# A change to a kernel

A Trainium2 kernel in raw Bass. Each change is traced through the code before it is run; then its result is given, and at the end why.

## The inputs

From the reference program:

~~~python
kernel_name = 'mk_metaformer_d2_conv_nchw128_r2_4f5443'
~~~

The reference program's inputs, by name, type and shape:

~~~text
x: float32 [16, 64, 36, 100]
L0_conv_w_d: float32 [64, 64, 1, 9]
L0_conv_w_u: float32 [64, 64, 1, 9]
L0_conv_w_r: float32 [64, 64, 9, 1]
L0_conv_w_l: float32 [64, 64, 9, 1]
L0_ffn_gate_w: float32 [32, 64]
L0_ffn_gate_b: float32 [32]
L0_ffn_weight1: float32 [32, 65, 256]
L0_ffn_weight2: float32 [32, 257, 64]
L1_conv_w_d: float32 [64, 64, 1, 9]
L1_conv_w_u: float32 [64, 64, 1, 9]
L1_conv_w_r: float32 [64, 64, 9, 1]
L1_conv_w_l: float32 [64, 64, 9, 1]
L1_ffn_W: float32 [64, 64]
L1_ffn_V: float32 [64, 64]
L1_ffn_gamma: float32 [64]
L1_ffn_beta: float32 [64]
~~~

## The kernel

This version passes the check below.

~~~python
import concourse.bass as bass
from concourse import mybir
from contextlib import ExitStack
B, C, H, W = 16, 64, 36, 100
HB = B // 2
S = H * W
HP, WP = H // 2, W // 2
SLOT = S // 2
HALF = (HB + 1) * SLOT
KT = 9
OFFS = (0, -2, -1, 1, 2)
NO = len(OFFS)
CH_ROWS = 4
CH = CH_ROWS * W
NCH = H // CH_ROWS
RING = 3
E, D1, HID, D2, TOPK = 32, C + 1, 256, 257, 8
NG = 4
TC = 120
NTC = S // TC
SEG = 30
BODY = 4
EPS_C, EPS_T, EPS_BN = 1e-6, 1e-5, 1e-5
def metaformer(nc, x, conv_w, gate_w, gate_b, weight1, weight2, rnn_w, rnn_v, gamma, beta, out, t_dram, x1_dram, x2_dram):
    fp32 = mybir.dt.float32
    ALU = mybir.AluOpType
    ACT = mybir.ActivationFunctionType
    ds = bass.ds
    with ExitStack() as ctx:
        def sb(name, shape):
            return ctx.enter_context(nc.sbuf_tensor(name, shape, fp32))
        def sem(name):
            return ctx.enter_context(nc.semaphore(name))
        img = sb("img", [128, 2 * HALF])
        xl = sb("xl", [128, 2 * S])
        ring = sb("ring", [128, RING * CH])
        sq = sb("sq", [128, 2 * CH])
        rstd = sb("rstd", [128, CH])
        pick = sb("pick", [128, 254])
        spread = sb("spread", [128, 5 * 128])
        taps = sb("taps", [128, 4 * NO * 128])
        tt = sb("tt", [TC, 2 * 384])
        pooled = sb("pooled", [D1, B * E])
        ident = sb("ident", [128, 128])
        centre = sb("centre", [128, 128])
        average = sq[:, 0:128]
        gate = sb("gate", [128, 2 * 128])
        gbias = sb("gbias", [128, 1])
        top8 = sb("top8", [128, TOPK])
        stat = sb("stat", [128, 8])
        lhg = sb("lhg", [128, 2 * 128])
        graw = sb("graw", [E, C])
        vt = sb("vt", [65, 64])
        wraw_r = sb("wraw_r", [64, 128])
        wbd = sb("wbd", [128, 128])
        gb = sb("gb", [64, 2])
        bns = sb("bns", [128, NG * 2 * NCH * 6])
        bnm = sb("bnm", [128, 16])
        fold = sb("fold", [128, 128])
        warm = sb("warm", [1, 1])
        eps = sb("eps", [128, 5])
        ones = sb("ones", [1, B])
        PS = [ctx.enter_context(nc.psum_tensor(f"ps{i}", [128, 512], fp32)) for i in range(8)]
        def half(buf, h):
            return buf[h * 64:(h + 1) * 64]
        wraw = xl[:, 0:2 * C * KT]
        wt = xl[0:64, 2 * C * KT:2 * C * KT + 2 * KT * 128].rearrange("p (a k s o) -> p a k s o", a=2, k=KT, s=2)
        hidden = xl[:, S + 1024:S + 2048]
        outt = xl[0:64, S + 2048:S + 2560]
        yb = xl[0:65, 0:BODY * SEG * B].rearrange("p (s b t) -> p s b t", s=BODY, b=B)
        x2b = xl[0:64, 1920:3840].rearrange("p (b t) -> p b t", b=B)
        ob = xl[0:64, 3840:5760].rearrange("p (b t) -> p b t", b=B)
        wsc = [xl[:, 5760 + h * 64:5824 + h * 64] for h in range(2)]
        wrow = xl[0:64, 5888:5952]
        slots = img[:, :].rearrange("p (z b t) -> p z b t", z=2, b=HB + 1)
        lh = slots[:, 0, 1, 0:2 * NG * 128]
        def w1_at(e):
            z, b = [(0, 1), (0, 3), (0, 5), (0, 7), (0, 8)][e // 7]
            return slots[0:D1, z, b, (e % 7) * HID:(e % 7 + 1) * HID]
        def w2_at(c, e):
            return slots[:, 1, 1 + 2 * (2 * c + e // 16), (e % 16) * C:(e % 16 + 1) * C]
        def b2_at(e, n=1):
            if e < 16:
                return slots[0:1, 1, 8, e * C:(e + n) * C]
            return xl[0:1, S + 2560 + (e - 16) * C:S + 2560 + (e - 16 + n) * C]
        setup_dma, consts, gate_t, gate_ready = sem("setup_dma"), sem("consts"), sem("gate_t"), sem("gate_ready")
        centre_ready, pick_ready, spread_ready = sem("centre_ready"), sem("pick_ready"), sem("spread_ready")
        wdma, wtr, wcp, taps_ready = ([sem(f"{n}{l}") for l in range(2)] for n in ("wdma", "wtr", "wcp", "taps_ready"))
        class Norm:
            def __init__(self, n):
                self.loaded = [sem(f"{n}_loaded{r}") for r in range(RING)]
                self.stored = [sem(f"{n}_stored{r}") for r in range(RING)]
                self.copied = sem(f"{n}_copied")
                self.summed = sem(f"{n}_summed")
                self.centred = sem(f"{n}_centred")
                self.squared = sem(f"{n}_squared")
                self.var = sem(f"{n}_var")
                self.kept = sem(f"{n}_kept")
                self.std = sem(f"{n}_std")
                self.rstd = sem(f"{n}_rstd")
                self.spread = sem(f"{n}_spread")
                self.normed = sem(f"{n}_normed")
                self.mixed = sem(f"{n}_mixed")
                self.taken = sem(f"{n}_taken")
        ln = [Norm(f"ln{i}") for i in range(4)]
        state = [[sem(f"state{l}_{h}") for h in range(2)] for l in range(2)]
        conv = [[sem(f"conv{l}_{h}") for h in range(2)] for l in range(2)]
        relaid = [[sem(f"relaid{l}_{h}") for h in range(2)] for l in range(2)]
        top_max, top_found, exp_done, replaced, exp0_done, prob_diff, prob_ready = (
            sem(n) for n in ("top_max", "top_found", "exp_done", "replaced", "exp0_done", "prob_diff", "prob_ready"))
        prob_saved = sem("prob_saved")
        transposed, pool_mm, pool_read = sem("transposed"), sem("pool_mm"), sem("pool_read")
        tt_ready = [sem(f"tt_ready{j}") for j in range(2)]
        ew_dma, hid_mm, hid_act, eo_mm, outt_ready, lh_zero, lh_tr, lh_ready, lhg_ready = (
            sem(n) for n in ("ew_dma", "hid_mm", "hid_act", "eo_mm", "outt_ready", "lh_zero", "lh_tr", "lh_ready", "lhg_ready"))
        rdma, rnn_t, rnn_w_ready, bn_pe, bn_dve, bn_step, rnn_ready = (
            sem(n) for n in ("rdma", "rnn_t", "rnn_w_ready", "bn_pe", "bn_dve", "bn_step", "rnn_ready"))
        bn_std = sem("bn_std")
        pool_done = sem("pool_done")
        passed = sem("passed")
        step_mm, step_y, seg_done, x2_in, added, out_st = (
            sem(n) for n in ("step_mm", "step_y", "seg_done", "x2_in", "added", "out_st"))
        STEPS = [H - 1, H - 2, W - 1, W - 2]
        LINES0 = [1, H, 2 * H - 1, 2 * H + W - 2]
        STEPS0 = [0, H - 1, 2 * H - 3, 2 * H + W - 4]
        LINES = 2 * H + 2 * W - 4
        assert LINES == LINES0[3] + STEPS[3]
        def nat(t):
            v = t if len(t.shape) == 3 else t.rearrange("b c h w -> b c (h w)")
            return [v[h * HB:(h + 1) * HB].rearrange("b c t -> c b t") for h in range(2)]
        def nat_all(t):
            return t.rearrange("b c t -> c b t")
        def rows_view(p, h):
            return img[p[0]:p[1], h * HALF:(h + 1) * HALF].rearrange("p (b r j) -> p b r j", r=H, j=WP)
        def cols_view(p, h):
            return img[p[0]:p[1], h * HALF:(h + 1) * HALF].rearrange("p (b r j) -> p b r j", r=W, j=HP)
        LOW, HIGH, ALL = (0, 64), (64, 128), (0, 128)
        SIDE = (LOW, HIGH)
        def shape_of(k):
            rows = k < 2
            view, n, pairs = (rows_view, H, WP) if rows else (cols_view, W, HP)
            if k % 2 == 0:
                return view, int(rows), (lambda s: s), (lambda s: s + 1), pairs
            return view, int(rows), (lambda s: s * -1 + (n - 1)), (lambda s: s * -1 + (n - 2)), pairs
        SRC = [nat(x), nat(x), nat(t_dram), nat(x1_dram)]
        DST = [None, nat(t_dram), nat(x1_dram), nat(x2_dram)]
        EPS = [EPS_C, EPS_T, EPS_C, EPS_T]
        N2 = 2 * NCH
        PER = N2 // RING
        def unit(i, g, v):
            return 2 * g + v if i != 2 else g * -2 + (HB - 1 - v)
        def stat_rows(n):
            return n % 4, 2 * (n // 4)
        def token_pieces(k):
            a, b = k * CH, (k + 1) * CH
            if b <= SLOT:
                return [(0, 0, a, CH)]
            if a >= SLOT:
                return [(0, 1, a - SLOT, CH)]
            return [(0, 0, a, SLOT - a), (SLOT - a, 1, 0, b - SLOT)]
        def slot_tokens(z, b, a, m):
            return slots[:, z, ds(b, 1), a:a + m].rearrange("p b t -> p (b t)")
        def whole(b):
            return slots[:, :, ds(b, 1), :].rearrange("p z b t -> p z (b t)")
        spare = slots[:, :, HB, :]
        def own(eng):
            eng.sem_inc(passed, 1)
        NIT = S // (BODY * SEG)
        HIT = NIT // 2
        block = ctx.enter_context(nc.Block())
        def sp_norm(sp, i):
            st = ln[i]
            with sp.Fori(0, NG) as g:
                units = [sp.snap(unit(i, g, v)) for v in range(2)]
                def load(n):
                    v, k, r = n // NCH, n % NCH, n % RING
                    for h in range(2):
                        sp.dma_start(half(ring, h)[:, r * CH:(r + 1) * CH],
                                     SRC[i][h][:, ds(units[v], 1), k * CH:(k + 1) * CH].rearrange("c b t -> c (b t)")
                                     ).then_inc(st.loaded[r], 16)
                for n in range(RING - 1):
                    load(n)
                for n in range(N2):
                    v, k, r = n // NCH, n % NCH, n % RING
                    if DST[i] is not None:
                        sp.wait_ge(st.summed, g * N2 + (n + 1))
                        for h in range(2):
                            sp.dma_start(DST[i][h][:, ds(units[v], 1), k * CH:(k + 1) * CH].rearrange("c b t -> c (b t)"),
                                         half(ring, h)[:, r * CH:(r + 1) * CH]).then_inc(st.stored[r], 16)
                    m = n + RING - 1
                    if m < N2:
                        if n >= 1:
                            sp.wait_ge(st.centred, g * N2 + n)
                            if DST[i] is not None:
                                sp.wait_ge(st.stored[m % RING], 32 * (g * PER + ((n - 1) // RING + 1)))
                        load(m)
                sp.wait_ge(st.centred, g * N2 + N2)
                if DST[i] is not None:
                    for r in range(RING):
                        sp.wait_ge(st.stored[r], 32 * (g * PER + PER))
                own(sp)
        def sp_taps(sp, l):
            for q in range(4):
                sp.dma_start(half(wraw, q % 2)[:, (q // 2) * C * KT:(q // 2 + 1) * C * KT],
                             conv_w[4 * l + q].rearrange("o i a b -> o (i a b)")).then_inc(wdma[l], 16)
        @block.sync
        def _(sp):
            sp.dma_start(graw[:, :], gate_w).then_inc(setup_dma, 16)
            for q in range(4):
                sp.dma_start(gbias[q * E:(q + 1) * E, :], gate_b.rearrange("(e a) -> e a", a=1)).then_inc(setup_dma, 16)
            sp_taps(sp, 0)
            sp.dma_start(wraw_r[:, 0:64], rnn_w).then_inc(rdma, 16)
            sp.dma_start(wraw_r[:, 64:128], rnn_v).then_inc(rdma, 16)
            sp.dma_start(gb[:, 0:1], gamma.rearrange("(e a) -> e a", a=1)).then_inc(rdma, 16)
            sp.dma_start(gb[:, 1:2], beta.rearrange("(e a) -> e a", a=1)).then_inc(rdma, 16)
            sp_norm(sp, 0)
            sp_norm(sp, 1)
            sp.wait_ge(pool_read, NG)
            sp.wait_ge(prob_saved, NG)
            for e0 in range(0, E, 7):
                n = min(7, E - e0)
                z, b = [(0, 1), (0, 3), (0, 5), (0, 7), (0, 8)][e0 // 7]
                sp.dma_start(slots[0:D1, z, b, 0:n * HID].rearrange("p (e h) -> p e h", e=n),
                             weight1[e0:e0 + n].rearrange("e d h -> d e h")).then_inc(ew_dma, 16)
            for c in range(2):
                for e0 in (0, 16):
                    sp.dma_start(slots[:, 1, 1 + 2 * (2 * c + e0 // 16), 0:16 * C].rearrange("p (e o) -> p e o", e=16),
                                 weight2[e0:e0 + 16, c * 128:(c + 1) * 128, :].rearrange("e p o -> p e o")).then_inc(ew_dma, 16)
            for e0 in (0, 16):
                sp.dma_start(b2_at(e0, 16).rearrange("p (e o) -> p e o", e=16),
                             weight2[e0:e0 + 16, HID:D2, :].rearrange("e p o -> p e o")).then_inc(ew_dma, 16)
            sp_taps(sp, 1)
            sp_norm(sp, 2)
            sp_norm(sp, 3)
            sp.wait_ge(rnn_ready, 1)
            with sp.Fori(0, NIT) as i:
                sp.dma_start(x2b, nat_all(x2_dram)[:, :, ds(i * (BODY * SEG), BODY * SEG)]).then_inc(x2_in, 16)
                sp.wait_ge(added, i * BODY + 2 * BODY)
                sp.dma_start(nat_all(out.rearrange("b c h w -> b c (h w)"))[:, :, ds(i * (BODY * SEG), BODY * SEG)],
                             ob).then_inc(out_st, 16)
            sp.wait_ge(out_st, 16 * (NIT + 1))
        @block.gpsimd
        def _(pool):
            done = [0]
            def alone(ins):
                done[0] += 1
                ins.then_inc(pool_done, 1)
                pool.wait_ge(pool_done, done[0])
            for buf, value in ((ident, 0.0), (average, 0.0), (fold, 0.0), (gate, 0.0), (wbd, 0.0), (taps, 0.0), (ones, 1.0),
                               (pooled, 1.0)):
                alone(pool.memset(buf[:, :], value))
            for n, value in enumerate(EPS + [EPS_BN]):
                alone(pool.memset(eps[:, n:n + 1], value))
            for h in range(2):
                alone(pool.memset(half(average, h)[:, h * 64:(h + 1) * 64], 1.0 / C))
            for base in (0, 64, -64):
                alone(pool.affine_select(out=fold[:, :], in_=fold[:, :], compare_op=ALU.not_equal, fill=0.5, base=base,
                                         pattern=[[-1, 128]], channel_multiplier=1))
            pool.affine_select(out=ident[:, :], in_=ident[:, :], compare_op=ALU.not_equal, fill=1.0, base=0,
                               pattern=[[-1, 128]], channel_multiplier=1).then_inc(consts, 1)
            alone(pool.memset(pick[:, :], 0.0))
            for h in range(2):
                alone(pool.memset(half(pick, h)[:, 126 + h:127 + h], 1.0 / C))
            alone(pool.memset(spread[:, :], 0.0))
            pool.sem_inc(pick_ready, 1)
            for n in range(N2 + 2):
                for h in range(2):
                    q, p = stat_rows(n)
                    part = spread[:, p * 64 + h * 64:p * 64 + (h + 1) * 64]
                    alone(pool.affine_select(out=part, in_=part, compare_op=ALU.not_equal, fill=1.0, base=-(32 * q + p + h),
                                             pattern=[[0, 64]], channel_multiplier=1))
            pool.sem_inc(spread_ready, 1)
            with pool.Fori(0, NG) as g:
                pool.wait_ge(prob_ready, g + 1)
                own(pool)
                pool.tensor_copy(whole(2 * g), spare).then_inc(prob_saved, 1)
            pool.wait_ge(eo_mm, 1)
            pool.memset(lh, 0.0).then_inc(lh_zero, 1)
            pool.wait_ge(lh_ready, 1)
            pool.tensor_copy(lhg[:, :], lh[:, (NG - 1) * 256:NG * 256]).then_inc(lhg_ready, 1)
            with pool.Fori(0, NG - 1) as g:
                pool.wait_ge(ln[2].summed, g * N2 + N2)
                own(pool)
                pool.tensor_copy(lhg[:, :], lh[:, ds(g * -256 + (NG - 2) * 256, 256)]).then_inc(lhg_ready, 1)
        def pe_taps(pe, l):
            pe.wait_ge(wdma[l], 64)
            wk = wraw.rearrange("p (a i k) -> p a k i", a=2, k=KT)
            for a in range(2):
                for k in range(KT):
                    if a == 1 and k % 4 == 0:
                        pe.wait_ge(wcp[l], k // 4 + 1)
                    last = pe.transpose(PS[4 + k // 4][0:64, (k % 4) * 128:(k % 4 + 1) * 128], wk[:, a, k, :], ident[:, :])
                    if k % 4 == 3 or k == KT - 1:
                        last.then_inc(wtr[l], 1)
        def pe_norm(pe, i, before=None, after=None, ending=None):
            st = ln[i]
            with pe.Fori(0, NG) as g:
                for n in range(N2 + 2):
                    if n < N2:
                        r = n % RING
                        if before:
                            before(g, n)
                        if i == 0:
                            pe.wait_ge(st.loaded[r], 32 * (g * PER + (n // RING + 1)))
                        else:
                            pe.wait_ge(st.summed, g * N2 + (n + 1))
                        if n >= RING:
                            pe.wait_ge(st.kept, g * N2 + (n - RING + 1))
                        pe.matmul(PS[r][:, 0:CH], centre[:, :], ring[:, r * CH:(r + 1) * CH], start=True, stop=True
                                  ).then_inc(st.centred, 1)
                    if n >= 2:
                        m = n - 2
                        q, p = stat_rows(m)
                        c0 = 126 - 32 * q - p
                        pe.wait_ge(st.squared, g * N2 + (m + 1))
                        pe.matmul(PS[3][:, 0:CH], pick[:, c0:c0 + 128], sq[:, (m % 2) * CH:(m % 2 + 1) * CH],
                                  start=(m == 0), stop=(m == N2 - 1)).then_inc(st.var, 1)
                pe.wait_ge(st.rstd, g + 1)
                for n in range(N2 + 2):
                    if n < N2:
                        q, p = stat_rows(n)
                        if n >= RING:
                            pe.wait_ge(st.normed, g * N2 + (n - RING + 1))
                        pe.matmul(PS[n % RING][:, 0:CH], spread[32 * q:32 * q + 32, p * 64:p * 64 + 128],
                                  rstd[32 * q:32 * q + 32, :], start=True, stop=True).then_inc(st.spread, 1)
                    if n >= 2 and after:
                        after(g, n - 2)
                pe.wait_ge(st.normed, g * N2 + N2)
                if ending:
                    ending(g)
                own(pe)
        def pe_sweep(pe, l, k):
            view, s0, src, _, pairs = shape_of(k)
            with pe.Fori(0, STEPS[k]) as s:
                at = pe.snap(src(s))
                for h in range(2):
                    acc = PS[h][:, 0:HB * pairs].rearrange("p (b j) -> p b j", b=HB)
                    v = view(ALL, h)
                    pe.wait_ge(state[l][h], s + LINES0[k])
                    for n, d in enumerate(OFFS):
                        lo, hi = max(0, -d), min(pairs, pairs - d)
                        last = pe.matmul(acc[:, :, lo:hi], taps[:, (k * NO + d + 2) * 128:(k * NO + d + 3) * 128],
                                         v[:, s0:s0 + HB, ds(at, 1), lo + d:hi + d].rearrange("p b r j -> p b (r j)"),
                                         start=(n == 0), stop=(n == NO - 1))
                    last.then_inc(conv[l][h], 1)
        def logits(pe, g, n):
            if n < NCH:
                return
            k = n - NCH
            if k >= 2:
                pe.wait_ge(ln[1].taken, g * NCH + (k - 1))
            pe.wait_ge(ln[1].normed, g * N2 + (n + 1))
            for v in range(2):
                last = pe.matmul(PS[5 + k % 2][:, 0:CH], gate[:, v * 128:(v + 1) * 128],
                                 xl[:, v * S + k * CH:v * S + (k + 1) * CH], start=(v == 0), stop=(v == 1))
            last.then_inc(ln[1].mixed, 1)
        def pooling(pe, g):
            pe.wait_ge(prob_ready, g + 1)
            for c in range(NTC + 1):
                if c < NTC:
                    bank = PS[5 + c % 2]
                    if c >= 2:
                        pe.wait_ge(tt_ready[c % 2], g * (NTC // 2) + c // 2)
                    pe.transpose(bank[0:TC, 0:128], slots[:, c // (NTC // 2), HB, (c % (NTC // 2)) * TC:(c % (NTC // 2) + 1) * TC], ident[:, :])
                    for v in range(2):
                        last = pe.transpose(bank[0:TC, 128 + v * 128:256 + v * 128],
                                            xl[:, v * S + c * TC:v * S + (c + 1) * TC], ident[:, :])
                    last.then_inc(transposed, 1)
                if c >= 1:
                    m = c - 1
                    pe.wait_ge(tt_ready[m % 2], g * (NTC // 2) + (m // 2 + 1))
                    o = (m % 2) * 384
                    for v in range(2):
                        last = pe.matmul(PS[v][:, 0:64], tt[:, o + 128 + v * 128:o + 256 + v * 128],
                                         tt[:, o + v * 64:o + (v + 1) * 64], start=(m == 0), stop=(m == NTC - 1))
                    last.then_inc(pool_mm, 1)
            pe.wait_ge(pool_read, g + 1)
        def mixture(pe, g, n):
            v, k = n // NCH, n % NCH
            if n == 0:
                pe.wait_ge(lhg_ready, g + 1)
            if n >= 2:
                pe.wait_ge(ln[2].summed, g * N2 + (n - 1))
            for o, z, a, m in token_pieces(k):
                last = pe.matmul(PS[5 + n % 2][:, o:o + m], lhg[:, (1 - v) * 128:(2 - v) * 128],
                                 slot_tokens(z, (HB - 2) - 2 * g, a, m), start=True, stop=True)
            last.then_inc(ln[2].mixed, 1)
        def rnn_input(pe, g, n):
            v, k = n // NCH, n % NCH
            if n >= 2:
                pe.wait_ge(ln[3].taken, g * N2 + (n - 1))
            pe.wait_ge(ln[3].normed, g * N2 + (n + 1))
            for o, z, a, m in token_pieces(k):
                last = pe.matmul(PS[5 + n % 2][:, o:o + m], wbd[:, :], slot_tokens(z, 2 * g + v, a, m), start=True, stop=True)
            last.then_inc(ln[3].mixed, 1)
        def fill_input(pe, bank, h, z, t0, c0, w, first):
            acc = PS[bank][0:64, 0:SEG * B].rearrange("p (t b) -> p b t", b=B)
            tok = slots[:, ds(z, 1), 0:HB, ds(t0 + c0, w)].rearrange("p z b t -> p (z b) t")
            pe.matmul(acc[:, h * HB:(h + 1) * HB, c0:c0 + w], wsc[h], tok, start=first, stop=True, skip_group_check=True)
        @block.tensor
        def _(pe):
            pe.wait_ge(consts, 1)
            pe.wait_ge(setup_dma, 80)
            pe.transpose(PS[7][0:C, 0:E], graw[:, :], ident[0:E, 0:E]).then_inc(gate_t, 1)
            pe.wait_ge(rdma, 64)
            pe.wait_ge(gate_ready, 1)
            for a in range(2):
                last = pe.transpose(PS[7][0:64, 64 + a * 64:128 + a * 64], wraw_r[:, a * 64:(a + 1) * 64], ident[0:64, 0:64])
            last.then_inc(rnn_t, 1)
            pe_taps(pe, 0)
            pe.wait_ge(wcp[0], 6)
            pe.wait_ge(centre_ready, 1)
            pe.wait_ge(pick_ready, 1)
            pe.wait_ge(spread_ready, 1)
            pe_norm(pe, 0)
            pe.wait_ge(taps_ready[0], 1)
            for k in range(4):
                pe_sweep(pe, 0, k)
            pe.wait_ge(gate_ready, 1)
            pe_norm(pe, 1, after=lambda g, n: logits(pe, g, n), ending=lambda g: pooling(pe, g))
            pe.wait_ge(ew_dma, 16 * 11)
            pv = pooled[:, :].rearrange("p (b e) -> p e b", e=E)
            for e in range(E):
                for c in range(2):
                    last = pe.matmul(PS[e // 16][:, (e % 16) * 32 + c * 16:(e % 16) * 32 + (c + 1) * 16],
                                     w1_at(e)[:, c * 128:(c + 1) * 128], pv[:, e, :], start=True, stop=True)
                if e % 16 == 15:
                    last.then_inc(hid_mm, 1)
            eo = PS[2][0:64, :].rearrange("p (b e) -> p e b", e=E)
            for e in range(E):
                if e % 16 == 0:
                    pe.wait_ge(hid_act, e // 16 + 1)
                for c in range(2):
                    pe.matmul(eo[:, e, :], w2_at(c, e), hidden[:, e * 32 + c * 16:e * 32 + (c + 1) * 16],
                              start=(c == 0), stop=False)
                last = pe.matmul(eo[:, e, :], b2_at(e), ones[:, 0:B], start=False, stop=True)
            last.then_inc(eo_mm, 1)
            pe.wait_ge(outt_ready, 1)
            for g in range(NG):
                last = pe.transpose(PS[3][:, g * 64:(g + 1) * 64], outt[:, g * 128:(g + 1) * 128], ident[0:64, 0:64])
            last.then_inc(lh_tr, 1)
            pe_taps(pe, 1)
            pe.wait_ge(wcp[1], 6)
            pe_norm(pe, 2, before=lambda g, n: mixture(pe, g, n))
            pe.wait_ge(taps_ready[1], 1)
            for k in range(4):
                pe_sweep(pe, 1, k)
            pe.wait_ge(rnn_w_ready, 1)
            pe_norm(pe, 3, after=lambda g, n: rnn_input(pe, g, n))
            pe.wait_ge(bn_dve, 1)
            pe.matmul(PS[7][:, 0:1], fold[:, :], bnm[:, 0:1], start=True, stop=True).then_inc(bn_pe, 1)
            pe.wait_ge(bn_dve, 2)
            pe.matmul(PS[7][:, 2:3], fold[:, :], bnm[:, 3:4], start=True, stop=True).then_inc(bn_pe, 1)
            pe.wait_ge(bn_dve, 3)
            pe.transpose(PS[7][0:64, 64:128], wrow, ident[0:64, 0:64])
            pe.transpose(PS[7][0:1, 128:192], bnm[0:64, 8:9], ident[0:64, 0:64]).then_inc(bn_pe, 1)
            pe.wait_ge(rnn_ready, 1)
            with pe.Fori(0, 2) as z:
                with pe.Fori(0, HIT) as j:
                    t0 = j * (BODY * SEG)
                    for h in range(2):
                        fill_input(pe, 0, h, z, t0, 0, SEG, h == 0)
                    for s in range(BODY):
                        for t in range(SEG):
                            n = s * SEG + t
                            if n == 0:
                                pe.wait_ge(step_y, BODY * SEG)
                                pe.sem_clear(step_y)
                            else:
                                pe.wait_ge(step_y, n)
                            if t == 0:
                                pe.sem_inc(seg_done, 1)
                            prev = yb[:, s, :, t - 1] if t else yb[:, (s - 1) % BODY, :, SEG - 1]
                            for c in range(2):
                                last = pe.matmul(PS[s % 2][c * 32:(c + 1) * 32, t * B:(t + 1) * B], vt[:, c * 32:(c + 1) * 32],
                                                 prev, start=False, stop=True, skip_group_check=True)
                            last.then_inc(step_mm, 1)
                            if s < BODY - 1 and t < 20:
                                fill_input(pe, (s + 1) % 2, t // 10, z, t0 + (s + 1) * SEG, (t % 10) * 3, 3, t == 0)
            pe.wait_ge(step_y, BODY * SEG)
            pe.sem_inc(seg_done, 1)
        def act_relayout(act, l):
            relayout(act, l, 1, lambda o, a: act.activation(o, a, ACT.Copy))
        def relayout(eng, l, h, move):
            eng.wait_ge(state[l][h], LINES0[2] - 1)
            eng.sem_inc(relaid[l][h], 1)
            with eng.Fori(0, HB) as b:
                eng.wait_ge(relaid[l][h], b + 1)
                own(eng)
                for hp in range(2):
                    for wp in range(2):
                        dst = cols_view(SIDE[hp], h)[:, ds(b, 1), wp::2, :].rearrange("p b w j -> p (b w) j")
                        src = rows_view(SIDE[wp], h)[:, ds(b + 1, 1), hp::2, :].rearrange("p b r j -> p j (b r)")
                        last = move(dst, src)
                last.then_inc(relaid[l][h], 1)
            eng.wait_ge(relaid[l][h], HB + 1)
            eng.sem_inc(state[l][h], 1)
        def act_norm(act, i, copy=False, ending=None):
            st = ln[i]
            with act.Fori(0, NG) as g:
                def natural(v, piece):
                    h, hp = piece // 2, piece % 2
                    dst = half(xl, h)[:, v * S:(v + 1) * S].rearrange("p (r w) -> p r w", w=W)[:, hp::2, :]
                    src = cols_view(SIDE[hp], h)[:, ds(unit(i, g, v), 1), :, :].rearrange("p b w j -> p j (b w)")
                    ins = act.activation(dst, src, ACT.Copy)
                    if piece == 3:
                        ins.then_inc(st.copied, 1)
                if copy:
                    for piece in range(4):
                        natural(0, piece)
                for n in range(N2):
                    act.wait_ge(st.kept, g * N2 + (n + 1))
                    if n >= 2:
                        act.wait_ge(st.var, g * N2 + (n - 1))
                    act.activation(sq[:, (n % 2) * CH:(n % 2 + 1) * CH], xl[:, n * CH:(n + 1) * CH], ACT.Square
                                   ).then_inc(st.squared, 1)
                    if copy and n in (1, 3, 5, 7):
                        natural(1, n // 2)
                act.wait_ge(st.var, g * N2 + N2)
                act.activation(rstd[:, :], PS[3][:, 0:CH], ACT.Sqrt, bias=eps[:, i:i + 1]).then_inc(st.std, 1)
                if ending:
                    ending(g)
                elif copy:
                    act.wait_ge(st.normed, g * N2 + N2)
                    own(act)
        def take_logits(act, g, k):
            act.wait_ge(ln[1].mixed, g * NCH + (k + 1))
            for o, z, a, m in token_pieces(k):
                last = act.activation(spare[:, z, a:a + m], PS[5 + k % 2][:, o:o + m], ACT.Identity, bias=gbias[:, 0:1])
            last.then_inc(ln[1].taken, 1)
        def route(act, g):
            for k in range(NCH):
                take_logits(act, g, k)
            act.wait_ge(top_found, g + 1)
            own(act)
            act.activation(whole(2 * g), spare, ACT.Exp, bias=stat[:, 0:1], accum_out=stat[:, 1:2]).then_inc(exp_done, 1)
            act.wait_ge(replaced, g + 1)
            act.activation(spare, spare, ACT.Exp, bias=stat[:, 0:1]).then_inc(exp0_done, 1)
            for c in range(1, NTC, 2):
                take_transposed(act, g, c, lambda o, a: act.activation(o, a, ACT.Copy))
            act.wait_ge(pool_mm, g * NTC + NTC)
            for v in range(2):
                for h in range(2):
                    last = act.activation(pooled[0:C, ds(g * 128 + (2 * v + h) * E, E)],
                                          half(PS[v], h)[:, h * E:(h + 1) * E], ACT.Copy)
            last.then_inc(pool_read, 1)
            act.wait_ge(prob_saved, g + 1)
            own(act)
        def take_transposed(eng, g, c, move):
            eng.wait_ge(transposed, g * NTC + (c + 1))
            if c >= 2:
                eng.wait_ge(pool_mm, g * NTC + (c - 1))
            move(tt[:, (c % 2) * 384:(c % 2 + 1) * 384], PS[5 + c % 2][0:TC, 0:384]).then_inc(tt_ready[c % 2], 1)
        @block.scalar
        def _(act):
            act.wait_ge(setup_dma, 80)
            act.wait_ge(consts, 1)
            act_norm(act, 0)
            act_relayout(act, 0)
            for h in range(2):
                act.wait_ge(state[0][h], LINES)
            act_norm(act, 1, copy=True, ending=lambda g: route(act, g))
            for j in range(2):
                act.wait_ge(hid_mm, j + 1)
                act.activation(hidden[:, j * 512:(j + 1) * 512], PS[j][:, :], ACT.Gelu).then_inc(hid_act, 1)
            act_norm(act, 2)
            act_relayout(act, 1)
            for h in range(2):
                act.wait_ge(state[1][h], LINES)
            act_norm(act, 3, copy=True)
            act.wait_ge(bn_pe, 2)
            act.activation(bnm[0:64, 4:5], PS[7][0:64, 2:3], ACT.Sqrt, bias=eps[0:64, 4:5]).then_inc(bn_std, 1)
            act.wait_ge(rnn_ready, 1)
            act.activation(warm[:, :], ones[0:1, 0:1], ACT.Sigmoid)
            with act.Fori(0, NIT) as i:
                for s in range(BODY):
                    act.wait_ge(added, i * BODY + (s + 1))
                    for t in range(SEG):
                        n = s * SEG + t
                        act.wait_ge(step_mm, n + 1)
                        if n == BODY * SEG - 1:
                            act.sem_clear(step_mm)
                        act.activation(yb[0:64, s, :, t], PS[s % 2][0:64, t * B:(t + 1) * B], ACT.Sigmoid).then_inc(step_y, 1)
        def dve_taps(dve, l):
            for a in range(2):
                for j, (k0, k1) in enumerate(((0, 4), (4, 8), (8, 9))):
                    dve.wait_ge(wtr[l], a * 3 + j + 1)
                    dve.tensor_copy(wt[:, a, k0:k1, :, :],
                                    PS[4 + j][0:64, 0:(k1 - k0) * 128].rearrange("p (k s o) -> p k s o", s=2, o=64)
                                    ).then_inc(wcp[l], 1)
            dve.wait_ge(wcp[l], 6)
            for q in range(4):
                for ip in range(2):
                    for op in range(2):
                        d0, d1 = (-2, 2) if ip == op else (-1, 2) if ip < op else (-2, 1)
                        k0 = 2 * d0 + 4 + ip - op
                        dst = half(taps, ip)[:, q * NO * 128:(q + 1) * NO * 128].rearrange("p (d o c) -> p d o c", d=NO, o=2)
                        last = dve.tensor_copy(dst[:, d0 + 2:d1 + 3, op, :], wt[:, q // 2, k0:k0 + 2 * (d1 - d0) + 1:2, q % 2, :])
            last.then_inc(taps_ready[l], 1)
            dve.wait_ge(taps_ready[l], 1)
        def dve_norm(dve, i, later=None, ending=None):
            st = ln[i]
            with dve.Fori(0, NG) as g:
                units = [dve.snap(unit(i, g, v) + 1) for v in range(2)]
                for n in range(N2 + 1):
                    if n < N2 and i > 0:
                        v, k, r = n // NCH, n % NCH, n % RING
                        rc = ring[:, r * CH:(r + 1) * CH]
                        dve.wait_ge(st.loaded[r], 32 * (g * PER + (n // RING + 1)))
                        if i == 2:
                            dve.wait_ge(st.mixed, g * N2 + (n + 1))
                            add = PS[5 + n % 2][:, 0:CH]
                        else:
                            dve.wait_ge(st.copied, g * 2 + (v + 1))
                            add = xl[:, v * S + k * CH:v * S + (k + 1) * CH]
                        dve.tensor_tensor(rc, add, rc, ALU.add).then_inc(st.summed, 1)
                    if n >= 1:
                        m = n - 1
                        dve.wait_ge(st.centred, g * N2 + (m + 1))
                        dve.tensor_copy(xl[:, m * CH:(m + 1) * CH], PS[m % RING][:, 0:CH]).then_inc(st.kept, 1)
                dve.wait_ge(st.std, g + 1)
                dve.reciprocal(rstd[:, :], rstd[:, :]).then_inc(st.rstd, 1)
                for n in range(N2 + 2):
                    if n < N2:
                        v, k = n // NCH, n % NCH
                        xc, rs = xl[:, n * CH:(n + 1) * CH], PS[n % RING][:, 0:CH]
                        dve.wait_ge(st.spread, g * N2 + (n + 1))
                        if i in (0, 2):
                            for h in range(2):
                                for wp in range(2):
                                    dst = rows_view(SIDE[wp], h)[:, ds(units[v], 1), k * CH_ROWS:(k + 1) * CH_ROWS, :]
                                    parity = (lambda t: half(t, h).rearrange("p (r j e) -> p r j e", j=WP, e=2)[:, :, :, wp])
                                    last = dve.tensor_tensor(dst.rearrange("p b r j -> p (b r) j"), parity(xc), parity(rs), ALU.mult)
                        elif i == 1:
                            last = dve.tensor_tensor(xc, xc, rs, ALU.mult)
                        else:
                            for o, z, a, c in token_pieces(k):
                                last = dve.tensor_tensor(slot_tokens(z, 2 * g + v, a, c), xc[:, o:o + c], rs[:, o:o + c], ALU.mult)
                        last.then_inc(st.normed, 1)
                    if n >= 2 and later:
                        later(g, n - 2)
                if ending:
                    ending(g)
        def dve_route(dve, g):
            dve.wait_ge(ln[1].taken, g * NCH + NCH)
            own(dve)
            dve.max(top8[:, :], spare).then_inc(top_max, 1)
            dve.wait_ge(top_max, g + 1)
            dve.tensor_scalar(stat[:, 0:1], top8[:, 0:1], -1.0, None, ALU.mult).then_inc(top_found, 1)
            dve.wait_ge(exp_done, g + 1)
            own(dve)
            dve.match_replace(spare, top8[:, :], spare, -1e30).then_inc(replaced, 1)
            dve.reciprocal(stat[:, 2:3], stat[:, 1:2])
            dve.wait_ge(exp0_done, g + 1)
            dve.tensor_tensor(spare, whole(2 * g), spare, ALU.subtract).then_inc(prob_diff, 1)
            dve.wait_ge(prob_diff, g + 1)
            dve.tensor_scalar(spare, spare, stat[:, 2:3], None, ALU.mult).then_inc(prob_ready, 1)
            for c in range(0, NTC, 2):
                take_transposed(dve, g, c, lambda o, a: dve.tensor_copy(o, a))
        def dve_sweep(dve, l, k):
            view, s0, _, target, pairs = shape_of(k)
            with dve.Fori(0, STEPS[k]) as s:
                at = dve.snap(target(s))
                for h in range(2):
                    acc = PS[h][:, 0:HB * pairs].rearrange("p (b j) -> p b j", b=HB)
                    line = view(ALL, h)[:, s0:s0 + HB, ds(at, 1), :].rearrange("p b r j -> p b (r j)")
                    dve.wait_ge(conv[l][h], s + (STEPS0[k] + 1))
                    dve.scalar_tensor_tensor(out=line, in0=acc, scalar=0.0, in1=line, op0=ALU.max, op1=ALU.add
                                             ).then_inc(state[l][h], 1)
        def dve_layer(dve, l):
            dve.wait_ge(ln[2 * l].normed, NG * N2)
            for h in range(2):
                dve.sem_inc(state[l][h], 1)
            dve_sweep(dve, l, 0)
            dve_sweep(dve, l, 1)
            relayout(dve, l, 0, lambda o, a: dve.tensor_copy(o, a))
            dve_sweep(dve, l, 2)
            dve_sweep(dve, l, 3)
        def bn_take(dve, g, n):
            dve.wait_ge(ln[3].mixed, g * N2 + (n + 1))
            dve.bn_stats(bns[:, ds(g * (N2 * 6) + n * 6, 6)], PS[5 + n % 2][:, 0:CH]).then_inc(ln[3].taken, 1)
        @block.vector
        def _(dve):
            dve.wait_ge(consts, 1)
            dve.tensor_tensor(centre[:, :], ident[:, :], average[:, :], ALU.subtract).then_inc(centre_ready, 1)
            dve.wait_ge(gate_t, 1)
            for v in range(2):
                for h in range(2):
                    c0 = v * 128 + v * 64 + h * E
                    last = dve.tensor_copy(half(gate, h)[:, c0:c0 + E], PS[7][0:C, 0:E])
            last.then_inc(gate_ready, 1)
            dve.wait_ge(rnn_t, 1)
            for h in range(2):
                dve.tensor_copy(half(wbd, h)[:, h * 64:(h + 1) * 64], PS[7][0:64, 64:128])
            dve.tensor_copy(vt[0:64, :], PS[7][0:64, 128:192]).then_inc(rnn_w_ready, 1)
            dve_taps(dve, 0)
            dve_norm(dve, 0)
            dve_layer(dve, 0)
            dve_norm(dve, 1, ending=lambda g: dve_route(dve, g))
            dve.wait_ge(eo_mm, 1)
            dve.tensor_copy(outt, PS[2][0:64, :]).then_inc(outt_ready, 1)
            dve.wait_ge(lh_zero, 1)
            dve.wait_ge(lh_tr, 1)
            for g in range(NG):
                for v in range(2):
                    for h in range(2):
                        p, c0 = v * 64 + h * E, (2 * g + v) * 128 + h * 64
                        last = dve.tensor_copy(lh[p:p + E, c0:c0 + 64], PS[3][p:p + E, g * 64:(g + 1) * 64])
            last.then_inc(lh_ready, 1)
            dve_taps(dve, 1)
            dve_norm(dve, 2)
            dve_layer(dve, 1)
            dve_norm(dve, 3, later=lambda g, n: bn_take(dve, g, n))
            def link(ins, n):
                ins.then_inc(bn_step, 1)
                dve.wait_ge(bn_step, n)
            dve.wait_ge(ln[3].taken, NG * N2)
            dve.bn_aggr(bnm[:, 0:2], bns[:, :]).then_inc(bn_dve, 1)
            dve.wait_ge(bn_pe, 1)
            link(dve.tensor_tensor(bnm[:, 2:3], bnm[:, 0:1], PS[7][:, 0:1], ALU.subtract), 1)
            dve.scalar_tensor_tensor(out=bnm[:, 3:4], in0=bnm[:, 2:3], scalar=bnm[:, 2:3], in1=bnm[:, 1:2],
                                     op0=ALU.mult, op1=ALU.add).then_inc(bn_dve, 1)
            dve.wait_ge(bn_std, 1)
            link(dve.reciprocal(bnm[0:64, 5:6], bnm[0:64, 4:5]), 2)
            link(dve.tensor_tensor(bnm[0:64, 6:7], bnm[0:64, 5:6], gb[:, 0:1], ALU.mult), 3)
            link(dve.tensor_tensor(bnm[0:64, 7:8], PS[7][0:64, 0:1], bnm[0:64, 6:7], ALU.mult), 4)
            link(dve.tensor_tensor(bnm[0:64, 8:9], gb[:, 1:2], bnm[0:64, 7:8], ALU.subtract), 5)
            dve.tensor_scalar(wrow, wraw_r[:, 0:64], bnm[0:64, 6:7], None, ALU.mult).then_inc(bn_dve, 1)
            for h in range(2):
                link(dve.memset(wsc[h], 0.0), 6 + h)
            link(dve.memset(yb[64:65], 1.0), 8)
            dve.memset(yb[0:64, BODY - 1, :, SEG - 1], 0.0).then_inc(step_y, BODY * SEG)
            dve.wait_ge(bn_pe, 3)
            for h in range(2):
                dve.tensor_copy(half(wsc[h], h), PS[7][0:64, 64:128])
            dve.tensor_copy(vt[64:65, :], PS[7][0:1, 128:192]).then_inc(rnn_ready, 1)
            dve.sem_inc(added, BODY)
            dve.sem_inc(out_st, 16)
            with dve.Fori(0, NIT) as i:
                dve.wait_ge(x2_in, i * 16 + 16)
                dve.wait_ge(out_st, i * 16 + 16)
                for s in range(BODY):
                    dve.wait_ge(seg_done, i * BODY + (s + 2))
                    dve.tensor_tensor(ob[:, :, s * SEG:(s + 1) * SEG], x2b[:, :, s * SEG:(s + 1) * SEG], yb[0:64, s, :, :],
                                      ALU.add).then_inc(added, 1)
_INS = ['x', 'L0_conv_w_d', 'L0_conv_w_u', 'L0_conv_w_r', 'L0_conv_w_l', 'L0_ffn_gate_w', 'L0_ffn_gate_b', 'L0_ffn_weight1',
        'L0_ffn_weight2', 'L1_conv_w_d', 'L1_conv_w_u', 'L1_conv_w_r', 'L1_conv_w_l', 'L1_ffn_W', 'L1_ffn_V', 'L1_ffn_gamma',
        'L1_ffn_beta']
_OUTS = [((B, C, H, W), 'float32')]
def kernel(**inputs):
    import numpy as _np
    import concourse.bacc as _bacc
    from concourse import mybir as _mybir
    from concourse.bass_utils import run_bass_kernel_spmd as _run
    nc = _bacc.Bacc("TRN2", target_bir_lowering=False, num_devices=1)
    arrays, a = {}, {}
    for name in _INS:
        v = _np.ascontiguousarray(inputs[name])
        arrays[f"in_{name}_dram"] = v
        a[name] = nc.dram_tensor(f"in_{name}_dram", v.shape, _mybir.dt.from_np(v.dtype), kind="ExternalInput").ap()
    outs = [nc.dram_tensor(f"out_{i}_dram", shape, _mybir.dt.from_np(_np.dtype(dtype)), kind="ExternalOutput").ap()
            for i, (shape, dtype) in enumerate(_OUTS)]
    scratch = [nc.dram_tensor(f"{n}_dram", (B, C, S), _mybir.dt.float32, kind="Internal").ap() for n in ("t", "x1", "x2")]
    metaformer(nc, a['x'], [a[f"L{l}_conv_w_{d}"] for l in range(2) for d in "durl"], a['L0_ffn_gate_w'], a['L0_ffn_gate_b'],
               a['L0_ffn_weight1'], a['L0_ffn_weight2'], a['L1_ffn_W'], a['L1_ffn_V'], a['L1_ffn_gamma'], a['L1_ffn_beta'],
               outs[0], *scratch)
    r = _run(nc, [arrays], core_ids=[0])
    return r.results[0]["out_0_dram"]
~~~

## The check

Each version is built for the chip and then run in the instruction-level simulator with its race detector on. The run must end, and the outputs must be finite and agree with the reference within bounds. A version can fail by a data race, a semaphore race, a deadlock, NaN or inf, wrong values, a read of memory that it has not written, or a refusal by the build. The simulator fills memory that was never written with NaN and refuses most reads of bytes that still belong to an earlier tile. The race detector takes semaphore waits and drains, with what follows from them, as order. Queue order serves between TensorE's matmuls and transposes, except in the row-tile case below; on another engine it does not order a compute instruction's write after an earlier compute instruction's read, whatever the distance. It also counts as data races, when nothing orders them, two engines on one PSUM bank and 32-partition quadrant, reads included; two matmuls from different row tiles of one tiling mode into one bank and quadrant; and two Pool instructions in which different Q7 cores both read or both write the same 16 partitions, the cores being counted from each operand's start partition. A wait on an engine's compute instruction covers its earlier compute instructions. Most reads of SBUF or PSUM bytes last written under another tensor's name are refused, padding included.

## Change 1, to the kernel above

~~~diff
--- before.py
+++ after.py
@@ -34,12 +34,13 @@
         img = sb("img", [128, 2 * HALF])
         xl = sb("xl", [128, 2 * S])
         ring = sb("ring", [128, RING * CH])
+        sums = sb("sums", [128, RING * CH])
         sq = sb("sq", [128, 2 * CH])
         rstd = sb("rstd", [128, CH])
         pick = sb("pick", [128, 254])
         spread = sb("spread", [128, 5 * 128])
         taps = sb("taps", [128, 4 * NO * 128])
-        tt = sb("tt", [TC, 2 * 384])
+        tt = sums[0:TC, 0:2 * 384]
         pooled = sb("pooled", [D1, B * E])
         ident = sb("ident", [128, 128])
         centre = sb("centre", [128, 128])
@@ -127,7 +128,7 @@
         assert LINES == LINES0[3] + STEPS[3]
         def nat(t):
             v = t if len(t.shape) == 3 else t.rearrange("b c h w -> b c (h w)")
-            return [v[h * HB:(h + 1) * HB].rearrange("b c t -> c b t") for h in range(2)]
+            return v.rearrange("(h b) c t -> h c b t", h=2)
         def nat_all(t):
             return t.rearrange("b c t -> c b t")
         def rows_view(p, h):
@@ -172,32 +173,27 @@
             st = ln[i]
             with sp.Fori(0, NG) as g:
                 units = [sp.snap(unit(i, g, v)) for v in range(2)]
-                def load(n):
-                    v, k, r = n // NCH, n % NCH, n % RING
-                    for h in range(2):
-                        sp.dma_start(half(ring, h)[:, r * CH:(r + 1) * CH],
-                                     SRC[i][h][:, ds(units[v], 1), k * CH:(k + 1) * CH].rearrange("c b t -> c (b t)")
-                                     ).then_inc(st.loaded[r], 16)
-                for n in range(RING - 1):
-                    load(n)
+                def chunk(t, n):
+                    v, k = n // NCH, n % NCH
+                    return t[:, :, ds(units[v], 1), k * CH:(k + 1) * CH].rearrange("h c b t -> h c (b t)")
+                def place(buf, n):
+                    r = n % RING
+                    return buf[:, r * CH:(r + 1) * CH]
+                for n in range(RING):
+                    sp.dma_start(place(ring, n), chunk(SRC[i], n)).then_inc(st.loaded[n % RING], 16)
                 for n in range(N2):
-                    v, k, r = n // NCH, n % NCH, n % RING
-                    if DST[i] is not None:
+                    if DST[i] is None:
+                        sp.wait_ge(st.centred, g * N2 + (n + 1))
+                        own(sp)
+                    else:
                         sp.wait_ge(st.summed, g * N2 + (n + 1))
-                        for h in range(2):
-                            sp.dma_start(DST[i][h][:, ds(units[v], 1), k * CH:(k + 1) * CH].rearrange("c b t -> c (b t)"),
-                                         half(ring, h)[:, r * CH:(r + 1) * CH]).then_inc(st.stored[r], 16)
-                    m = n + RING - 1
+                        sp.dma_start(chunk(DST[i], n), place(sums, n)).then_inc(st.stored[n % RING], 16)
+                    m = n + RING
                     if m < N2:
-                        if n >= 1:
-                            sp.wait_ge(st.centred, g * N2 + n)
-                            if DST[i] is not None:
-                                sp.wait_ge(st.stored[m % RING], 32 * (g * PER + ((n - 1) // RING + 1)))
-                        load(m)
-                sp.wait_ge(st.centred, g * N2 + N2)
+                        sp.dma_start(place(ring, m), chunk(SRC[i], m)).then_inc(st.loaded[m % RING], 16)
                 if DST[i] is not None:
                     for r in range(RING):
-                        sp.wait_ge(st.stored[r], 32 * (g * PER + PER))
+                        sp.wait_ge(st.stored[r], 16 * (g * PER + PER))
                 own(sp)
         def sp_taps(sp, l):
             for q in range(4):
@@ -294,6 +290,7 @@
                         last.then_inc(wtr[l], 1)
         def pe_norm(pe, i, before=None, after=None, ending=None):
             st = ln[i]
+            source = sums if DST[i] is not None else ring
             with pe.Fori(0, NG) as g:
                 for n in range(N2 + 2):
                     if n < N2:
@@ -301,12 +298,12 @@
                         if before:
                             before(g, n)
                         if i == 0:
-                            pe.wait_ge(st.loaded[r], 32 * (g * PER + (n // RING + 1)))
+                            pe.wait_ge(st.loaded[r], 16 * (g * PER + (n // RING + 1)))
                         else:
                             pe.wait_ge(st.summed, g * N2 + (n + 1))
                         if n >= RING:
                             pe.wait_ge(st.kept, g * N2 + (n - RING + 1))
-                        pe.matmul(PS[r][:, 0:CH], centre[:, :], ring[:, r * CH:(r + 1) * CH], start=True, stop=True
+                        pe.matmul(PS[r][:, 0:CH], centre[:, :], source[:, r * CH:(r + 1) * CH], start=True, stop=True
                                   ).then_inc(st.centred, 1)
                     if n >= 2:
                         m = n - 2
@@ -606,14 +603,16 @@
                     if n < N2 and i > 0:
                         v, k, r = n // NCH, n % NCH, n % RING
                         rc = ring[:, r * CH:(r + 1) * CH]
-                        dve.wait_ge(st.loaded[r], 32 * (g * PER + (n // RING + 1)))
+                        dve.wait_ge(st.loaded[r], 16 * (g * PER + (n // RING + 1)))
+                        if n >= RING:
+                            dve.wait_ge(st.stored[r], 16 * (g * PER + n // RING))
                         if i == 2:
                             dve.wait_ge(st.mixed, g * N2 + (n + 1))
                             add = PS[5 + n % 2][:, 0:CH]
                         else:
                             dve.wait_ge(st.copied, g * 2 + (v + 1))
                             add = xl[:, v * S + k * CH:v * S + (k + 1) * CH]
-                        dve.tensor_tensor(rc, add, rc, ALU.add).then_inc(st.summed, 1)
+                        dve.tensor_tensor(sums[:, r * CH:(r + 1) * CH], add, rc, ALU.add).then_inc(st.summed, 1)
                     if n >= 1:
                         m = n - 1
                         dve.wait_ge(st.centred, g * N2 + (m + 1))
~~~

### Trace

1. The hunks in order.
- Allocation: `sums` [128, 1200] fp32 is new. `tt` stops being its own tensor and becomes `sums[0:TC, 0:2 * 384]`, columns 0..767 of partitions 0..119.
- `nat`: returns one view `h c b t` in place of two.
- `sp_norm`: one DMA per chunk over 128 partitions; RING loads up front; stores read `sums`; store waits count 16s; load m = n + 3 is issued after `summed` (or `centred` when DST is None).
- `pe_norm`: centring reads `sums` when DST exists; the `loaded` count becomes 16.
- `dve_norm`: `loaded` count 16, a new `stored` wait for n >= 3, and the sum is written to `sums` rather than back to `ring`.

2. Space. `sums` adds 4800 bytes per partition and `tt` gave back 3072, so growth is 1728. The big items are img 129600, xl 28800, ring and sums 9600, taps 10240, sq 3200, spread 2560, pooled 2048, bns 1728, rstd 1600. With the small buffers the total is about 195.7 thousand bytes, against roughly 208 KiB (212992) usable. It fits.

3. Are the DMA operands legal? `place(ring, n)` is [128, 400]; `chunk(SRC[i], n)` is [2, 64, 400]. Both hold 51200 elements in the same order, partition h*64 + c. The SBUF side steps partitions in dim 0 only, as the rule on DMA patterns asks. In DRAM the h stride is 8*64*3600 and the c stride 3600, so h and c cannot be merged into one dim. Whether the builder takes shapes that differ with equal counts is not shown in the printed lines; this stays a small risk of refusal.

4. Load counts. PER = 18 / 3 = 6. For g = 0, n = 0 the wait is `loaded[0] >= 16`; n = 3 asks 32; n = 17 asks `loaded[2] >= 96`. Six loads of 16 per slot per group give 96, and g = 1 starts at 112. Can two loads share one semaphore in flight? Load 3 goes out after `summed >= 1`, and sum 0 had waited for `loaded[0] >= 16`. For norm 0, `centred >= 1` follows the PE wait on load 0. One load is in flight per slot, so the full-16 rule for DMA completion holds.

5. Is `ring` overwritten too early? For i > 0 only the DVE add reads `ring`, and load n + 3 follows `summed >= n + 1`. For i = 0 only the PE reads it, and the load follows `centred`. At a group's end the n = 17 wait covers everything, so the three loads of the next group are safe.

6. `sums` inside the loop. The DVE at n = 3 writes slot 0. Its readers are the store of chunk 0 and the centring matmul of chunk 0. `dve.wait_ge(st.stored[r], 16 * (g * PER + n // RING))` asks 16 at g = 0, n = 3, which is that store. The matmul was waited for at DVE trip 1 through `centred >= 1`. At n = 17 the ask is `stored[2] >= 80`, the store of chunk 14. At n = 0..2 of the next group there is no `stored` wait, but `loaded` there comes from a DMA that SP issues after `stored[r] >= 16 * (g * PER + PER)` for all r. This is ordered.

7. Liveness. DVE trip n needs load n (up front, or issued at SP trip n - 3) and store n - 3 (also SP trip n - 3, which needs only sum n - 3). No cycle appears.

8. `tt` as a part of `sums`: going from `tt` back to `sums`. In norm 1, group g + 1, the DVE writes slot 0 at n = 0 after `st.copied >= 2(g+1) + 1`. ACT makes that copy after its `route` of group g, which held `act.wait_ge(pool_mm, g * NTC + NTC)`. So all PE reads of `tt`, and the ACT writes before them, precede the new sum. That direction is ordered.

9. The other direction: from `sums` to `tt`. In norm 1 the last chunks of a group are n = 15 (slot 0, columns 0..399), 16 (slot 1, 400..799) and 17 (slot 2). Each is read by `sp.dma_start(chunk(DST[i], n), place(sums, n)).then_inc(st.stored[n % RING], 16)`. At the end of the same group `take_transposed` writes `tt[:, (c % 2) * 384:(c % 2 + 1) * 384]`: c = 0 by the DVE is columns 0..383, slot 0; c = 1 by ACT is columns 384..767, the end of slot 0 and most of slot 1. Which wait makes those writes follow the stores of chunks 15 and 16?

10. Among the waits before the DVE's c = 0 write are `transposed >= 30g + 1`, set by the PE after `prob_ready`; before it `exp0_done`, `exp_done`, `taken`, `spread`, `std`, `centred`. None of these comes from SP. The last DVE wait on `stored[0]` in the group is at n = 15, value 16 * (6g + 5), which covers the store of chunk 12 only. For slot 1 it is at n = 16 and covers chunk 13. The sixth store of each slot, 16 * (6g + 6), is awaited only by SP at its group end. SP then does `own(sp)`, an increment of `passed`, on which no printed line waits.

11. Could a load carry the order? `loaded` values in group g come from DMAs issued no later than SP trip 14 (m = 17), before the stores of 15 and 16 are issued at all. Loads of group g + 1 follow the SP wait, but the DVE looks at them only after the `tt` writes. `prob_saved` and `prob_ready` run between Pool, ACT, DVE and PE. So nothing closes the question: the DMA read of `sums[0:120, 0:400]` for chunk 15 and the DVE write of columns 0..383 have no path of waits between them, and the same holds for ACT at c = 1 against chunks 15 and 16. In time the second norm loop and the routing lie between, so values probably stay right, but a gap in time is not an order.

12. Remaining places. The PE's centring reads of chunks 15 and 16 precede `tt` writes through `centred`. Norm 3 and norm 2 do not use `tt`, and norm 2's first sum waits on `loaded`, issued after all norm 1 stores. DRAM stores of t are awaited by SP before norm 2 loads them. All bytes of a `sums` slot are written under the same tensor's name before a read.

13. Weighing. The store-to-`tt` conflict exists on every schedule, first met in group 0 of norm 1. The 2-D against 3-D DMA shapes could stop the build earlier, but nothing printed says so. Forecast: the race detector reports a write to `sums` through `tt` against a pending store's read.

Verdict before the run: it fails with a data race (chance of passing: 7 in 100).

### Result

The version failed with a data race.

~~~text
RaceCondition: Single-core race (core 0)
WRITE(sums) without proper synchronization with prior op READ(sums) that updates ln1_stored0 to 96, but this WRITE only waited on ln1_stored0 >= 80. The prior op is SDMA packets on HWDGE queue of SP (qSPDynamicHW) engines 0,1 (#118 on engine 0).
Prior Instruction I-405 :  SP DMACopy wait:S[ln1_summed]>=R[SP_tmp_402] out=[dt.float32@t_dram_set:R[SP_tmp_381][[1843200, 2], [3600, 64], [1, 400]], R64[SP_bcreg1_lo:SP_bcreg1_hi]] in=[dt.float32@sums_set:[[1200, 128], [1, 1], [1, 400]], R64[SP_bcreg1_lo:SP_bcreg1_hi]] queue=qSPDynamicHW mode=Copy oob_is_err=True cce_op=AluOpType.bypass single_packet=False ant_dge_precooked=False  update:S[ln1_stored0]+=16
Current Instruction I-5967 : DVE TensorCopy wait:S[transposed]>=R[DVE_tmp_5964] out=[dt.float32@sums_set:[[1200, 120], [1, 384]]] in=[dt.float32@ps5_set:[[512, 120], [1, 384]]]  update:S[tt_ready0]++1
~~~

## Trying a fix

Step 10 found it. I-405 is the store of chunk 15, raising `ln1_stored0` to 96; I-5967 is DVE's c = 0 `take_transposed`, covered only to 80. ACT's c = 1 shares the slip on slots 0 and 1. One PE wait before `transposed` can supply both orders.

~~~diff
--- before.py
+++ after.py
@@ -354,4 +354,6 @@
         def pooling(pe, g):
             pe.wait_ge(prob_ready, g + 1)
+            for r in range(2):
+                pe.wait_ge(ln[1].stored[r], 16 * (g * PER + PER))
             for c in range(NTC + 1):
                 if c < NTC:
~~~

Every write of `tt` follows `transposed`, which now follows the sixth stores of slots 0 and 1: 96 in group 0, then 96 more per group. `tt` ends at column 767, so slot 2 is untouched. Those stores need only `summed`, so no cycle forms, and SP issues the next store on a slot after the same count. No space is added. A hidden ordering fault elsewhere remains the main risk. Chance of passing: 90 in 100.

The patched version passed the check.

The run confirms that waiting for 16 * (g * PER + PER) on slots 0 and 1 before the transposes satisfies the check; the patched version was not run on a chip. It cures the fault and keeps the change. The patch adds two PE waits, one for each slot, and not one as the text before it says. It gives up overlap: even the first transposes, which touch no `sums` bytes, wait for both stores. Waits ahead of the `take_transposed` loops in `dve_route` and `route` are another place. No run tested the wait on slot 1 alone.

## Why change 1 failed

The check takes semaphore waits and drains, with what follows from them, as order, so a DVE or ACT write over bytes that a DMA reads needs a path of them that shows that DMA's read complete. The message shows that the path reached only the count 80, while the store of chunk 15 raises it to 96. Before the change `tt` was its own tensor, which no DMA read, so its writes needed no order against a store.

On a chip the hazard is real too, since the Trainium skill's overview says engines run in parallel and only semaphores order them, and its DMA page says only the full count shows completion. Whether data would be corrupted is not run; the routing in between likely leaves the store ample time.

The trace in hindsight. Steps 9 to 11 decided it, and they hold when recounted.

Step 3's open doubt about the 2-D against 3-D DMA shapes is settled: the build took `[[1843200, 2], [3600, 64], [1, 400]]` against `[[1200, 128], [1, 1], [1, 400]]`. Step 3 did not mention that the outer 2 confines the DMA to two engines, as the message's "engines 0,1" shows.

The conflict of ACT's write at c = 1 with chunks 15 and 16 follows from the code but is not in the message. The patched version orders that write as well, through `transposed`.

To carry over. When a scratch tensor becomes a view of a buffer that DMAs read, check that each engine writing the view is ordered, directly or through another engine, after the completion of the last stores that read the bytes it overwrites, and not only after the earlier ones its loop awaited before reusing a slot.
